# A change to a kernel

A Trainium2 kernel in Tile for eight cores. Each change is traced through the code before it is run; then its result is given, and at the end why.

## The inputs

From the reference program:

~~~python
kernel_name = 'mk_flamingo_gated_d1_seqx_r4_173103'
~~~

The reference program's inputs, by name, type and shape, before any split over the cores:

~~~text
x: bfloat16 [32, 112, 256]
ctx_1024: bfloat16 [32, 375, 256]
g_xattn: bfloat16 [1]
g_ffn: bfloat16 [1]
L0_xattn_Wq: bfloat16 [64, 256]
L0_xattn_bq: bfloat16 [64]
L0_xattn_Wk: bfloat16 [64, 256]
L0_xattn_bk: bfloat16 [64]
L0_xattn_Wv: bfloat16 [256, 256]
L0_xattn_bv: bfloat16 [256]
L0_ffn_Wr: bfloat16 [256, 8]
L0_ffn_norm_w: bfloat16 [8, 256]
L0_ffn_Wg: bfloat16 [8, 256, 512]
L0_ffn_Wu: bfloat16 [8, 256, 512]
L0_ffn_Wd: bfloat16 [8, 512, 256]
L0_ffn_f_norm: bfloat16 [256]
L0_ffn_fWg: bfloat16 [256, 128]
L0_ffn_fWu: bfloat16 [256, 128]
L0_ffn_fWd: bfloat16 [128, 256]
~~~

## The kernel

This version passes the check below.

~~~python
from concourse import mybir
import concourse.bass as bass
from concourse.replica_groups import get_cc_xor_peer_info
import ml_dtypes
import numpy as np
ACT = mybir.ActivationFunctionType
OP = mybir.AluOpType
AX = mybir.AxisListType
F32 = mybir.dt.float32
BF = mybir.dt.bfloat16
I32 = mybir.dt.int32
NB, S, D, SK, E, F = 4, 112, 256, 375, 8, 512
T = NB * S
KJ, KP = 3, 125
CAP = 1024.0
SLOTS = 16
LAG = 3
GROUPS = [list(range(8))]
def input_shard_spec():
    ax = ("core_a", "core_b", "hbm")
    return {"x": (ax, None, None), "ctx_1024": (ax, None, None)}
def _consts():
    b = np.zeros((128, 128 + 112 + 32 + 3 + 32 + 64), np.float32)
    b[:, :128] = np.eye(128)
    b[:112, 128:240] = np.triu(np.ones((112, 112)), 1)
    b[:32, 240:272] = np.tril(np.ones((32, 32)), -1)
    i = np.arange(32)
    b[:32, 272:275] = np.stack([i % 8, i // 8, i + 1], 1)
    b[:, 275:307] = 31 - np.arange(32)
    b[:, 307:371] = (np.arange(8)[None, :] < np.arange(8)[:, None]).astype(np.float32).reshape(-1)
    return b.astype(ml_dtypes.bfloat16)
def kernel(tc, ins, outs):
    nc = tc.nc
    out = outs[0]
    pid = nc.gpsimd.partition_id()
    v, a, g, t, sy = nc.vector, nc.scalar, nc.gpsimd, nc.tensor, nc.sync
    cb_np = _consts()
    cb_d = nc.inline_tensor(cb_np, name="cbf")
    with tc.sbuf_pool(name="c", bufs=1) as cp, tc.sbuf_pool(name="w", bufs=2) as wp, tc.psum_pool(
        name="ps", bufs=1
    ) as pp:
        def psA(shape, dt=F32):
            return pp.tile(shape, dt, tag="A", bufs=2, name="psA")
        def psB(shape, dt=F32):
            return pp.tile(shape, dt, tag="B", bufs=2, name="psB")
        def psT(shape, dt=BF):
            return pp.tile(shape, dt, tag="T", bufs=2, name="pT")
        def psTf(shape):
            return psT(shape, F32)
        xs = cp.tile([S, NB, D], BF, name="xs")
        cb = cp.tile([128, cb_np.shape[1]], BF, name="cb")
        ctx = cp.tile([KP, NB, KJ, D], BF, name="ctx")
        wqk = cp.tile([64, 2, D], BF, name="wqk")
        bqk = cp.tile([64, 2], BF, name="bqk")
        wv = cp.tile([128, 2, D], BF, name="wv")
        bvb = cp.tile([KP, D], BF, name="bvb")
        gg = cp.tile([128, 2], BF, name="gg")
        wr = cp.tile([128, 2, E], BF, name="wr")
        nw9 = cp.tile([9, D], BF, name="nw9")
        fg = cp.tile([128, 2, 128], BF, name="fg")
        fu = cp.tile([128, 2, 128], BF, name="fu")
        fd = cp.tile([128, D], BF, name="fd")
        def load_ctx(b):
            sy.dma_start(out=ctx[:, b], in_=ins["ctx_1024"][b].rearrange("(p j) d -> p j d", j=KJ))
        sy.dma_start(out=xs[:], in_=ins["x"][:].rearrange("b s d -> s b d"))
        a.dma_start(out=cb[:], in_=cb_d[:, :])
        load_ctx(0)
        a.dma_start(out=wqk[:, 1, :], in_=ins["L0_xattn_Wk"][:, :])
        sy.dma_start(out=wqk[:, 0, :], in_=ins["L0_xattn_Wq"][:, :])
        load_ctx(1)
        g.dma_start(out=gg[:, 0:1], in_=ins["g_xattn"][:].partition_broadcast(128))
        g.dma_start(out=bqk[:, 1:2], in_=ins["L0_xattn_bk"][:].unsqueeze(1))
        g.dma_start(out=bqk[:, 0:1], in_=ins["L0_xattn_bq"][:].unsqueeze(1))
        load_ctx(2)
        load_ctx(3)
        g.dma_start(out=gg[:, 1:2], in_=ins["g_ffn"][:].partition_broadcast(128))
        wgu = cp.tile([128, E, 2048], BF, name="wgu")
        wd = cp.tile([128, E, 1024], BF, name="wd")
        wgu5 = wgu[:].rearrange("p e (k g f) -> p e k g f", k=2, g=2)
        sides = [
            lambda: sy.dma_start(out=wv[:], in_=ins["L0_xattn_Wv"][:].rearrange("(k p) d -> p k d", p=128)),
            lambda: sy.dma_start(out=bvb[:], in_=ins["L0_xattn_bv"][:].partition_broadcast(KP)),
            lambda: sy.dma_start(out=nw9[0:8, :], in_=ins["L0_ffn_norm_w"][:, :]),
            lambda: sy.dma_start(out=nw9[8:9, :], in_=ins["L0_ffn_f_norm"][:].unsqueeze(0)),
            lambda: sy.dma_start(out=wr[:], in_=ins["L0_ffn_Wr"][:].rearrange("(p k) e -> p k e", k=2)),
            lambda: sy.dma_start(out=fg[:], in_=ins["L0_ffn_fWg"][:].rearrange("(p k) f -> p k f", k=2)),
            lambda: sy.dma_start(out=fu[:], in_=ins["L0_ffn_fWu"][:].rearrange("(p k) f -> p k f", k=2)),
            lambda: sy.dma_start(out=fd[:], in_=ins["L0_ffn_fWd"][:, :]),
        ]
        for e in range(E):
            for gu, w in ((0, "Wg"), (1, "Wu")):
                if sides:
                    sides.pop(0)()
                sy.dma_start(out=wgu5[:, e, :, gu, :], in_=ins[f"L0_ffn_{w}"][e].rearrange("(p k) f -> p k f", k=2))
        for e in range(E):
            sy.dma_start(out=wd[:, e].rearrange("p (f d) -> p f d", f=4), in_=ins["L0_ffn_Wd"][e].rearrange("(k p) f -> p k f", p=128))
        ident = cb[:, 0:128]
        lt = cb[:S, 128:240]
        lt32 = cb[:32, 240:272]
        desc = cb[:32, 272:275]
        iota = cb[:32, 275:307]
        rlt = cb[:S, 307:371].rearrange("p (a b) -> p a b", a=8)
        ones = cp.tile([S, 128], BF, name="ones")
        pw = cp.tile([S, 2], F32, name="pw")
        ev = cp.tile([S, 2, 2], F32, name="ev")
        y = pp.tile([S, NB, D], F32, name="y")
        yflat = y[:].rearrange("p b d -> p (b d)")
        dm = cp.tile([128, 384], BF, name="dm")
        v.memset(dm[:], 0.0)
        v.memset(ones[:], 1.0)
        v.memset(pw[:], -0.5)
        for i, c in enumerate((1.0, 1.0 + 1e-6, 1e-5, 1e-11)):
            v.memset(ev[:, i // 2, i % 2 : i % 2 + 1], c)
        hot = cp.tile([1, 1], F32, name="hot")
        a.activation(hot[:], dm[0:1, 0:1], ACT.Sigmoid)
        def warm(n, src):
            w = src.shape[1]
            for _ in range(n):
                t.matmul(y[:, 0, 0:w], lhsT=dm[:, 0:S], rhs=src, start=True, stop=True, skip_group_check=True)
        def zero(q):
            t.matmul(yflat[:, q * 512 : (q + 1) * 512], lhsT=dm[:, 0:S], rhs=dm[:, 0:1].to_broadcast([128, 512]), start=True, stop=False, skip_group_check=True)
        def pad():
            t.matmul(y[:, 1, 0:256], lhsT=dm[:, 0:S], rhs=dm[:, 128:384], start=False, stop=False, skip_group_check=True)
        warm(16, dm[:, 128:384])
        with tc.manual_schedule(engines={mybir.EngineType.PE, mybir.EngineType.Activation, mybir.EngineType.DVE, mybir.EngineType.Pool}):
            st = cp.tile([S, NB, 6], F32, name="st")
            mv = cp.tile([S, NB, 2], F32, name="mv")
            rs = cp.tile([S, NB], F32, name="rs")
            xn = cp.tile([S, NB, D], BF, name="xn")
            wqkT = cp.tile([128, 2, 2, 64], BF, name="wqkT")
            ctxT = cp.tile([128, NB, 2, SK], BF, name="ctxT")
            kT = cp.tile([64, NB, SK], BF, name="kT")
            bqf = cp.tile([64, 2], F32, name="bqf")
            xnT = cp.tile([128, 2, T], BF, name="xnT")
            qT = cp.tile([64, T], BF, name="qT")
            tg = cp.tile([128, 2], F32, name="tg")
            wvT = cp.tile([128, 2, D], BF, name="wvT")
            nwT = cp.tile([128, 2, 9], F32, name="nwT")
            sg = cp.tile([KP, NB, KJ, S], BF, name="sg")
            sgs = cp.tile([KP, NB, S], BF, name="sgs")
            uT = cp.tile([128, NB, 2, S], BF, name="uT")
            x1 = cp.tile([S, NB, D], F32, name="x1")
            st2 = cp.tile([S, NB, 6], F32, name="st2")
            mv2 = cp.tile([S, NB, 2], F32, name="mv2")
            sc = cp.tile([S, NB, 2], F32, name="sc")
            h = cp.tile([S, NB, D], BF, name="h")
            hT = cp.tile([128, 2, NB, S], BF, name="hT")
            hf = cp.tile([128, 2, NB, S], BF, name="hf")
            L = cp.tile([S, NB, E], F32, name="L")
            ir = cp.tile([S, NB], F32, name="ir")
            hb = cp.tile([S, NB], F32, name="hb")
            m8 = cp.tile([S, NB, 8], F32, name="m8")
            def ctx_t(b, ps, copy):
                pt = ps([128, 2, KJ, 126], BF)
                for k in range(2):
                    for j in range(KJ):
                        t.transpose(pt[:, k, j, 0:KP], ctx[:, b, j, k * 128 : (k + 1) * 128], ident[:KP, :KP])
                copy(ctxT[:, b].rearrange("p k (j c) -> p k j c", j=KJ), pt[:, :, :, 0:KP])
            def kproj(b, ps, e=None):
                pk = ps([64, SK])
                for k in range(2):
                    t.matmul(pk[:], lhsT=wqkT[:, 1, k, :], rhs=ctxT[:, b, k, :], start=k == 0, stop=k == 1)
                if e is v:
                    v.tensor_scalar(kT[:, b, :], pk[:], bqf[:, 1:2], None, OP.add)
                else:
                    a.activation(kT[:, b, :], pk[:], ACT.Identity, bias=bqf[:, 1:2])
            for q in (0, 2):
                for b in (q, q + 1):
                    v.bn_stats(st[:, b], xs[:, b])
                for b in (q, q + 1):
                    v.bn_aggr(mv[:, b], st[:, b])
                v.tensor_scalar(rs[:, q : q + 2], mv[:, q : q + 2, 1], 1e-5, None, OP.add)
                g.tensor_tensor(rs[:, q : q + 2], rs[:, q : q + 2], pw[:], OP.pow)
                if q == 0:
                    g.tensor_copy(bqf[:], bqk[:])
            def xn_norm(q):
                for b in (q, q + 1):
                    v.tensor_scalar(xn[:, b], xs[:, b], mv[:, b, 0:1], rs[:, b : b + 1], OP.subtract, OP.mult)
            def xn_t(q, ps, copy):
                pt = ps([128, 2, 2 * S], BF)
                for b in range(2):
                    for k in range(2):
                        t.transpose(pt[:, k, b * S : (b + 1) * S], xn[:, q + b, k * 128 : (k + 1) * 128], ident[:S, :S])
                copy(xnT[:, :, q * S : (q + 2) * S], pt[:])
            def qproj(q, ps):
                pq = ps([64, 2 * S])
                r = slice(q * S, (q + 2) * S)
                for k in range(2):
                    t.matmul(pq[:], lhsT=wqkT[:, 0, k, :], rhs=xnT[:, k, r], start=k == 0, stop=k == 1)
                if q:
                    a.activation(qT[:, r], pq[:], ACT.Identity, bias=bqf[:, 0:1])
                else:
                    v.tensor_scalar(qT[:, r], pq[:], bqf[:, 0:1], None, OP.add)
            def scores(b):
                pz = (psA if b % 2 else psB)([KP, KJ, S])
                for j in range(KJ):
                    t.matmul(pz[:, j, :], lhsT=kT[:, b, j * KP : (j + 1) * KP], rhs=qT[:, b * S : (b + 1) * S], start=True, stop=True, skip_group_check=True)
                a.activation(sg[:, b], pz[:], ACT.Sigmoid, scale=0.125)
                g.tensor_tensor(sgs[:, b], sg[:, b, 0], sg[:, b, 1], OP.add)
                g.tensor_tensor(sgs[:, b], sgs[:, b], sg[:, b, 2], OP.add)
            ctx_t(0, psB, a.copy)
            pt = psT([128, 2, 2, 64])
            for i in (1, 0):
                for k in range(2):
                    t.transpose(pt[:, i, k, :], wqk[:, i, k * 128 : (k + 1) * 128], ident[:64, :64])
            v.tensor_copy(wqkT[:], pt[:])
            xn_norm(0)
            warm(2, dm[:, 128:384])
            ctx_t(1, psA, v.tensor_copy)
            xn_t(0, psB, v.tensor_copy)
            xn_norm(2)
            kproj(0, psTf)
            ctx_t(2, psA, v.tensor_copy)
            qproj(0, psB)
            xn_t(2, psT, a.copy)
            ctx_t(3, psT, v.tensor_copy)
            scores(0)
            a.activation(tg[:], gg[:], ACT.Tanh)
            g.tensor_scalar(bvb[:], bvb[:], tg[:KP, 0:1], None, OP.mult)
            kproj(1, psA)
            qproj(2, psTf)
            kproj(2, psTf, v)
            scores(1)
            px = []
            def attend(b):
                pu = psT([128, 2, S], F32)
                for k in range(2):
                    for j in range(KJ):
                        t.matmul(pu[:, k, :], lhsT=ctx[:, b, j, k * 128 : (k + 1) * 128], rhs=sg[:, b, j, :], start=(k == 0 and j == 0), stop=j == KJ - 1, skip_group_check=True)
                if b < 2:
                    v.tensor_scalar(uT[:, b], pu[:], tg[:, 0:1], None, OP.mult)
                else:
                    a.activation(uT[:, b], pu[:], ACT.Copy, scale=tg[:, 0:1])
            def project(b):
                p = (psA if b % 2 else psB)([S, D])
                px.append(p)
                t.matmul(p[:], lhsT=ident[:S, :S], rhs=xs[:, b], start=True, stop=False)
                t.matmul(p[:], lhsT=sgs[:, b], rhs=bvb[:], start=False, stop=False)
                for k in range(2):
                    t.matmul(p[:], lhsT=uT[:, b, k, :], rhs=wvT[:, k, :], start=False, stop=k == 1)
            def stats(b):
                v.bn_stats(st2[:, b], px[b][:])
                v.bn_aggr(mv2[:, b], st2[:, b])
                v.scalar_tensor_tensor(sc[:, b], ev[:, 0], mv2[:, b, 1:2], ev[:, 1], OP.mult, OP.add)
                g.tensor_tensor(sc[:, b], sc[:, b], pw[:], OP.pow)
            def norm(b):
                if b < 2:
                    v.scalar_tensor_tensor(hb[:, b : b + 1], mv2[:, b, 0:1], -1.0, sc[:, b, 1:2], OP.mult, OP.mult)
                    a.activation(h[:, b], px[b][:], ACT.Identity, scale=sc[:, b, 1:2], bias=hb[:, b : b + 1])
                else:
                    v.tensor_scalar(h[:, b], px[b][:], mv2[:, b, 0:1], sc[:, b, 1:2], OP.subtract, OP.mult)
            def turn(lo, hi, copy):
                p = psT([128, 2, hi - lo, S])
                for b in range(lo, hi):
                    if b > lo:
                        zero(0)
                        zero(1)
                    for k in range(2):
                        t.transpose(p[:, k, b - lo, :], h[:, b].rearrange("p (d k) -> p k d", k=2)[:, k], ident[:S, :S])
                copy(hT[:, :, lo:hi], p[:])
            kproj(3, psA, v)
            scores(2)
            attend(0)
            pt = psT([128, 2, D])
            for k in range(2):
                for o in range(2):
                    t.transpose(pt[:, k, o * 128 : (o + 1) * 128], wv[:, o, k * 128 : (k + 1) * 128], ident[:])
            v.tensor_copy(wvT[:], pt[:])
            scores(3)
            attend(1)
            project(0)
            attend(2)
            project(1)
            stats(0)
            attend(3)
            project(2)
            stats(1)
            project(3)
            norm(0)
            stats(2)
            norm(1)
            stats(3)
            zero(0)
            pt = psT([128, 2, 10])
            for k in range(2):
                t.transpose(pt[:, k, 0:9], nw9[:].rearrange("p (d k) -> p k d", k=2)[:, k], ident[:9, :9])
            v.tensor_copy(nwT[:], pt[:, :, 0:9])
            norm(2)
            turn(0, 2, a.copy)
            zero(0)
            zero(1)
            a.copy(x1[:, 0], px[0][:])
            a.copy(x1[:, 1], px[1][:])
            norm(3)
            def fall_h(q):
                for k in range(2):
                    v.tensor_scalar(hf[:, k, q : q + 2], hT[:, k, q : q + 2], nwT[:, k, 8:9], None, OP.mult)
            fall_h(0)
            turn(2, 3, a.copy)
            v.reciprocal(ir[:], sc[:, :, 1])
            v.tensor_tensor(ir[:], sc[:, :, 0], ir[:], OP.mult)
            zero(0)
            zero(1)
            a.copy(x1[:, 2], px[2][:])
            a.copy(x1[:, 3], px[3][:])
            pfg = psA([128, T])
            pfu = psB([128, T])
            def fall_gu(i):
                for k in range(2):
                    t.matmul((pfg, pfu)[i][:], lhsT=(fg, fu)[i][:, k, :], rhs=hf[:, k].rearrange("p b s -> p (b s)"), start=k == 0, stop=k == 1)
            pl = psT([S, NB, E], F32)
            turn(3, 4, v.tensor_copy)
            for b in range(NB):
                if b == NB - 1:
                    zero(0)
                for k in range(2):
                    t.matmul(pl[:, b], lhsT=hT[:, k, b, :], rhs=wr[:, k, :], start=k == 0, stop=k == 1, skip_group_check=True)
            fall_h(2)
            pad()
            fall_gu(0)
            fall_gu(1)
            v.tensor_tensor(L[:], pl[:], ir[:].unsqueeze(2).to_broadcast([S, NB, E]), OP.mult)
            for b in range(NB):
                v.max(m8[:, b], L[:, b])
            mask = cp.tile([S, NB, E], BF, name="mask")
            dl = cp.tile([S, NB, E], F32, name="dl")
            s1 = cp.tile([S, NB, E], F32, name="s1")
            s2 = cp.tile([S, NB, E], F32, name="s2")
            sm = cp.tile([S, NB], F32, name="sm")
            wz = cp.tile([S, 33], F32, name="wz")
            wt = wz[:, 1:33].rearrange("p (b e) -> p b e", b=NB)
            ws = cp.tile([S, NB], F32, name="ws")
            fl = cp.tile([32, 2], F32, name="fl")
            flb = cp.tile([32, 1], BF, name="flb")
            oh = cp.tile([32, 32], BF, name="oh")
            mine = cp.tile([128, E], F32, name="mine")
            every = cp.tile([128, 8, E], F32, name="every")
            loc = cp.tile([S, NB, E], F32, name="loc")
            par = cp.tile([1, 32, 3], I32, name="par")
            cnt = cp.tile([1, 1], I32, name="cnt")
            why = "the list holds only constants of desc, and zeros"
            def load_v(s):
                _, (er, br, wc) = nc.values_load_multi_w_load_instructions(s, engines=[mybir.EngineType.DVE], min_val=0, max_val=32, skip_runtime_bounds_check_because=why)
                er = nc.s_assert_within(er, 0, E - 1, skip_runtime_bounds_check_because=why)
                br = nc.s_assert_within(br, 0, NB - 1, skip_runtime_bounds_check_because=why)
                return er, br, wc
            def load_t(s):
                _, (ep, bp) = nc.values_load_multi_w_load_instructions(s, engines=[mybir.EngineType.PE], min_val=0, max_val=7, skip_runtime_bounds_check_because=why)
                return ep, nc.s_assert_within(bp, 0, NB - 1, skip_runtime_bounds_check_because=why)
            v.tensor_tensor(mask[:], L[:], m8[:, :, 1:2].to_broadcast([S, NB, E]), OP.is_ge)
            v.tensor_tensor(dl[:], L[:], m8[:, :, 0:1].to_broadcast([S, NB, E]), OP.subtract)
            a.activation(s1[:], dl[:], ACT.Sigmoid)
            a.activation(s2[:], dl[:], ACT.Sigmoid, scale=-1.0)
            pc = psT([32, 1], F32)
            t.matmul(pc[:], lhsT=mask[:].rearrange("p b e -> p (b e)"), rhs=ones[:, 0:1], start=True, stop=True)
            ptt = psT([128, E], F32)
            for b in range(NB):
                t.matmul(ptt[:], lhsT=ones[:], rhs=mask[:, b, :], start=b == 0, stop=b == NB - 1)
            v.tensor_scalar(flb[:], pc[:], 0.5, None, OP.is_ge)
            v.tensor_copy(fl[:, 0:1], flb[:])
            pad()
            pc = psT([32, 1], F32)
            t.matmul(pc[:], lhsT=lt32, rhs=flb[:], start=True, stop=True)
            v.tensor_copy(mine[:], ptt[:])
            v.tensor_copy(fl[:, 1:2], pc[:])
            v.reciprocal(s2[:], s2[:])
            v.tensor_scalar(oh[:], iota, fl[:, 1:2], fl[:, 0:1], OP.is_equal, OP.mult)
            pcn = psB([S, NB, E])
            t.matmul(pcn[:].rearrange("p b e -> p (b e)"), lhsT=lt, rhs=mask[:].rearrange("p b e -> p (b e)"), start=True, stop=False, skip_group_check=True)
            for b in range(NB - 1):
                n = NB - 1 - b
                t.matmul(pcn[:, b + 1 :, :], lhsT=ones[:, :S], rhs=mask[:, b : b + 1, :].to_broadcast([S, n, E]), start=False, stop=b == NB - 2, skip_group_check=True)
            with tc.collective(replica_groups=GROUPS, shared_outs=[every[:]], sems=1, stream="cnt") as cc:
                inc = cc.remote_dma_broadcast_einops(every[:], mine[:], remote_sem=cc.sems[0], repeat="R p f -> S p R f")
                cc.wait_inc(cc.sems[0], inc, acquire=[every[:]])
            v.tensor_copy(loc[:], pcn[:])
            v.tensor_tensor(s1[:], s1[:], s2[:], OP.mult)
            zero(1)
            zero(0)
            pc = psT([1, 4, 32], F32)
            for q in range(3):
                t.matmul(pc[:, q, :], lhsT=desc[:, q : q + 1], rhs=oh[:], start=True, stop=True, skip_group_check=True)
            t.matmul(pc[:, 3, 0:1], lhsT=flb[:], rhs=ones[:32, 0:1], start=True, stop=True, skip_group_check=True)
            v.tensor_copy(par[:].rearrange("p s q -> p q s"), pc[:, 0:3, :])
            def load_four(e):
                four = par[0:1, 32 - SLOTS : 36 - SLOTS, 0:3].rearrange("p s q -> p (s q)")
                _, r = nc.values_load_multi_w_load_instructions(four, engines=[e], min_val=0, max_val=32, skip_runtime_bounds_check_because=why)
                return [(nc.s_assert_within(r[q], 0, E - 1, skip_runtime_bounds_check_because=why), nc.s_assert_within(r[q + 1], 0, NB - 1, skip_runtime_bounds_check_because=why), r[q + 2]) for q in (0, 3, 6, 9)]
            first_t = load_four(mybir.EngineType.PE)
            first = load_four(mybir.EngineType.DVE)
            t.matmul(yflat[:, 0:32], lhsT=dm[:, 0:S], rhs=wgu[:, :, 0:2048:512], start=True, stop=False, skip_group_check=True)
            live = {}
            def scale(u):
                er, br, wc = first[u] if u < 4 else load_v(par[0:1, 32 - SLOTS + u, 0:3])
                hs = wp.tile([128, 2, S], BF, name="hs", bufs=3)
                scaled(er, br, hs)
                live[u] = wc, hs
            def scaled(er, br, hs):
                for k in range(2):
                    i = v.tensor_scalar(hs[:, k, :], hT[:, k, bass.ds(br, 1), :].rearrange("p b s -> p (b s)"), nwT[:, k, bass.ds(er, 1)], None, OP.mult)
                return i
            scale(0)
            scale(1)
            v.tensor_copy(cnt[:], pc[:, 3, 0:1])
            v.memset(wz[:, 0:1], 0.0)
            v.tensor_reduce(sm[:], s1[:], AX.X, OP.add)
            v.tensor_tensor(s1[:], s1[:], mask[:], OP.mult)
            v.reciprocal(sm[:], sm[:])
            v.tensor_tensor(wt, s1[:], sm[:].unsqueeze(2).to_broadcast([S, NB, E]), OP.mult)
            v.tensor_reduce(ws[:], wt, AX.X, OP.add)
            def prepare(b):
                g.tensor_scalar(pre[:, b], x1[:, b], cA[:, b : b + 1], cB[:, b : b + 1], OP.mult, OP.add)
                g.tensor_scalar(fb[:, b], fb[:, b], ko[:, b : b + 1], None, OP.mult)
                g.tensor_tensor(pre[:, b], fb[:, b], pre[:, b], OP.add)
            def finish(b):
                v.scalar_tensor_tensor(ot[:S, b], y[:, b], kg[:, b : b + 1], pre[:, b], OP.mult, OP.add)
                for arm in tc.SwitchCoreId([mybir.EngineType.Pool], n=128):
                    r = arm.logical % 8
                    if r:
                        to = get_cc_xor_peer_info(arm.logical, r)
                        cc.remote_dma(all_o[b][:, r], ot[:, b], remote_sem=cc.sems[b], pid=to.peer_pid, routing_id=to.peer_routing_id, dma_engine_mask=to.peer_dma_mask)
                    else:
                        if b == 0:
                            cc.wait_entry_barrier(synchronizes=[])
                        total = sum(get_cc_xor_peer_info(arm.logical ^ q, q).peer_dma_mask.bit_count() for q in range(1, 8))
                        cc.wait_inc(cc.sems[b], total, acquire=[all_o[b][:]])
                sy.dma_start(out=out[b], in_=ot[:S, b])
                sy.dma_start(out=out[:, :, :].rearrange("(r b) s d -> b s r d", b=NB)[b, :, 1:8], in_=all_o[b][:S, 1:8])
            gf = cp.tile([128, T], BF, name="gf")
            uf = cp.tile([128, T], BF, name="uf")
            af = cp.tile([128, NB, S], BF, name="af")
            a.activation(gf[:], pfg[:], ACT.Gelu)
            a.copy(uf[:], pfu[:])
            g.tensor_tensor(af[:].rearrange("p b s -> p (b s)"), gf[:], uf[:], OP.mult)
            pre = cp.tile([S, NB, D], F32, name="pre")
            ot = cp.tile([128, NB, D], BF, name="ot")
            g.memset(ot[96:128], 0.0)
            all_o = [cp.tile([128, 8, D], BF, name=f"all_o{b}") for b in range(NB)]
            for b in range(NB):
                for r in range(1, 8):
                    g.memset(all_o[b][:, r], 0.0)
            ko = cp.tile([S, NB], F32, name="ko")
            kg = cp.tile([S, NB], F32, name="kg")
            cA = cp.tile([S, NB], F32, name="cA")
            cB = cp.tile([S, NB], F32, name="cB")
            def coefficients():
                rl = cp.tile([S, 8], F32, name="rl")
                g.tensor_copy(rl[:].unsqueeze(1), rlt[:, bass.ds(pid, 1), :])
                bs = cp.tile([S, E, 8], F32, name="bs")
                g.tensor_tensor(bs[:], every[:S].rearrange("p r e -> p e r"), rl[:].unsqueeze(1).to_broadcast([S, E, 8]), OP.mult)
                for n in (4, 2, 1):
                    g.tensor_tensor(bs[:, :, 0:n], bs[:, :, 0:n], bs[:, :, n : 2 * n], OP.add)
                g.tensor_tensor(loc[:], loc[:], bs[:, :, 0].unsqueeze(1).to_broadcast([S, NB, E]), OP.add)
                g.tensor_scalar(loc[:], loc[:], CAP, None, OP.is_ge)
                g.tensor_tensor(loc[:], loc[:], mask[:], OP.mult)
                for n in (4, 2, 1):
                    g.tensor_tensor(loc[:, :, 0:n], loc[:, :, 0:n], loc[:, :, n : 2 * n], OP.add)
                g.tensor_scalar(ko[:], loc[:, :, 0], 0.5, tg[:S, 1:2], OP.is_ge, OP.mult)
                g.tensor_scalar(kg[:], ko[:], tg[:S, 1:2], -1.0, OP.subtract, OP.mult)
                g.tensor_tensor(cA[:], kg[:], ws[:], OP.mult)
                g.tensor_scalar(cA[:], cA[:], tg[:S, 1:2], None, OP.add)
                g.tensor_tensor(cA[:], cA[:], sc[:, :, 0], OP.mult)
                g.tensor_tensor(cB[:], cA[:], mv2[:, :, 0], OP.mult)
                g.tensor_scalar(cB[:], cB[:], -1.0, None, OP.mult)
                g.tensor_scalar(cA[:], cA[:], 1.0, None, OP.add)
            fb = cp.tile([S, NB, D], BF, name="fb")
            def fall_down(q):
                pf = psT([S, 2, D], F32)
                for b in (q, q + 1):
                    t.matmul(pf[:, b - q], lhsT=af[:, b, :], rhs=fd[:], start=True, stop=True, skip_group_check=True)
                a.copy(fb[:, q : q + 2], pf[:])
                for b in (q, q + 1):
                    prepare(b)
            def more():
                nblk = nc.values_load(cnt[0:1, 0:1], min_val=0, max_val=32, skip_runtime_bounds_check_because=why)
                x = tc.alloc_semaphore("more")
                pg, pu, pt = psA([S, F]), psB([S, F]), psT([128, 4, S])
                hs, gt, at, aT = (wp.tile(sh, BF, name=n + "m", bufs=1) for n, sh in (("hs", [128, 2, S]), ("gt", [S, F]), ("at", [S, 4, 128]), ("aT", [128, 4, S])))
                ends = (mybir.EngineType.PE, mybir.EngineType.Activation, mybir.EngineType.DVE)
                with tc.If(nblk > SLOTS):
                    with tc.tile_critical(name="more"):
                        with nc.Fori(SLOTS, nblk, engines=ends) as i:
                            i = nc.s_assert_within(i, SLOTS, 31, skip_runtime_bounds_check_because=why)
                            c = (i - SLOTS) * 6
                            er, br, wc = load_v(par[0:1, bass.ds(31 - i, 1), 0:3])
                            ep, bp = load_t(par[0:1, bass.ds(31 - i, 1), 0:2])
                            v.wait_ge(x, c)
                            scaled(er, br, hs).then_inc(x, 1)
                            t.wait_ge(x, c + 1)
                            for gu, dst in ((0, pg), (1, pu)):
                                for k in range(2):
                                    mm = t.matmul(dst[:], lhsT=hs[:, k, :], rhs=wgu[:, bass.ds(ep, 1), (k * 2 + gu) * F : (k * 2 + gu + 1) * F], start=k == 0, stop=k == 1)
                            mm.then_inc(x, 1)
                            a.wait_ge(x, c + 2)
                            a.activation(gt[:], pg[:], ACT.Gelu).then_inc(x, 1)
                            v.wait_ge(x, c + 3)
                            v.scalar_tensor_tensor(at[:].rearrange("p f c -> p (f c)"), gt[:], wz[:, bass.ds(wc, 1)], pu[:], OP.mult, OP.mult).then_inc(x, 1)
                            t.wait_ge(x, c + 4)
                            for f in range(4):
                                mm = t.transpose(pt[:, f, :], at[:, f, :], ident[:S, :S])
                            mm.then_inc(x, 1)
                            a.wait_ge(x, c + 5)
                            a.copy(aT[:], pt[:]).then_inc(x, 1)
                            t.wait_ge(x, c + 6)
                            for f in range(4):
                                t.matmul(y[:, bass.ds(bp, 1), :], lhsT=aT[:, f, :], rhs=wd[:, bass.ds(ep, 1), f * D : (f + 1) * D], start=False, stop=False, skip_group_check=True)
            def blocks():
                ends = [SLOTS - 7, SLOTS - 5, SLOTS - 3]
                done = [0]
                def downs(s):
                    for _ in range(2):
                        if LAG <= s and done[0] <= s - 2:
                            ep, bp, aT = live[done[0]]
                            for f in range(4):
                                t.matmul(y[:, bass.ds(bp, 1), :], lhsT=aT[:, f, :], rhs=wd[:, bass.ds(ep, 1), f * D : (f + 1) * D], start=False, stop=False, skip_group_check=True)
                            if done[0] in ends[:2]:
                                finish(ends.index(done[0]))
                            done[0] += 1
                def turns(s):
                    if 0 <= s - 1 < SLOTS:
                        ep, bp, at = live[s - 1]
                        pt = psT([128, 4, S])
                        aT = wp.tile([128, 4, S], BF, name="aT", bufs=LAG + 2)
                        n = 1 if s < SLOTS else 2
                        for i in range(n):
                            if i:
                                pt = psT([128, 4, S])
                            c = slice(i * 4 // n, (i + 1) * 4 // n)
                            for f in range(4)[c]:
                                t.transpose(pt[:, f, :], at[:, f, :], ident[:S, :S])
                            a.copy(aT[:, c], pt[:, c])
                        live[s - 1] = ep, bp, aT
                    downs(s)
                following = first_t[0][:2]
                for s in range(SLOTS + 2):
                    if 1 < s + 1 < SLOTS:
                        scale(s + 1)
                    if s < SLOTS:
                        wc, hs = live[s]
                        ep, bp = following
                        pg = psA([S, F])
                        pu = psB([S, F])
                        for gu, dst in ((0, pg), (1, pu)):
                            for k in range(2):
                                t.matmul(dst[:], lhsT=hs[:, k, :], rhs=wgu[:, bass.ds(ep, 1), (k * 2 + gu) * F : (k * 2 + gu + 1) * F], start=k == 0, stop=k == 1)
                        if s < 3:
                            following = first_t[s + 1][:2]
                        elif s + 1 < SLOTS:
                            following = load_t(par[0:1, 33 - SLOTS + s, 0:2])
                        gt = wp.tile([S, F], BF, name="gt", bufs=3)
                        at = wp.tile([S, 4, 128], BF, name="at", bufs=3)
                        n = 1 if s < SLOTS - 1 else 2
                        for i in range(n):
                            c = slice(i * F // n, (i + 1) * F // n)
                            a.activation(gt[:, c], pg[:, c], ACT.Gelu)
                            v.scalar_tensor_tensor(at[:].rearrange("p f c -> p (f c)")[:, c], gt[:, c], wz[:, bass.ds(wc, 1)], pu[:, c], OP.mult, OP.mult)
                        live[s] = ep, bp, at
                    turns(s)
                    if s == SLOTS - 1:
                        finish(NB - 2)
                    if s in (4, 5):
                        fall_down(2 * s - 8)
                    if s == 6:
                        more()
            coefficients()
            with tc.collective(replica_groups=GROUPS, shared_outs=[o[:] for o in all_o], sems=NB, stream="out") as cc:
                blocks()
                finish(NB - 1)
~~~

## The check

Each version is built for the chip and then run in the instruction-level simulator with its race detector on. The run must end, and the outputs must be finite and agree with the reference within bounds. A version can fail by a data race, a semaphore race, a deadlock, NaN or inf, wrong values, a read of memory that it has not written, or a refusal by the build. The simulator fills memory that was never written with NaN and refuses most reads of bytes that still belong to an earlier tile. Tile gives a tile its slot at its first write; tiles of one tag take their slots in the order in which the code first writes them, while other ready work may be reordered; a deadlock over slots is found when the kernel is built.

## Change 1, to the kernel above

~~~diff
--- before.py
+++ after.py
@@ -351,6 +351,7 @@
             v.tensor_tensor(dl[:], L[:], m8[:, :, 0:1].to_broadcast([S, NB, E]), OP.subtract)
             a.activation(s1[:], dl[:], ACT.Sigmoid)
             a.activation(s2[:], dl[:], ACT.Sigmoid, scale=-1.0)
+            g.tensor_tensor(s1[:], s1[:], s2[:], OP.divide)
             pc = psT([32, 1], F32)
             t.matmul(pc[:], lhsT=mask[:].rearrange("p b e -> p (b e)"), rhs=ones[:, 0:1], start=True, stop=True)
             ptt = psT([128, E], F32)
@@ -363,7 +364,6 @@
             t.matmul(pc[:], lhsT=lt32, rhs=flb[:], start=True, stop=True)
             v.tensor_copy(mine[:], ptt[:])
             v.tensor_copy(fl[:, 1:2], pc[:])
-            v.reciprocal(s2[:], s2[:])
             v.tensor_scalar(oh[:], iota, fl[:, 1:2], fl[:, 0:1], OP.is_equal, OP.mult)
             pcn = psB([S, NB, E])
             t.matmul(pcn[:].rearrange("p b e -> p (b e)"), lhsT=lt, rhs=mask[:].rearrange("p b e -> p (b e)"), start=True, stop=False, skip_group_check=True)
@@ -373,8 +373,7 @@
             with tc.collective(replica_groups=GROUPS, shared_outs=[every[:]], sems=1, stream="cnt") as cc:
                 inc = cc.remote_dma_broadcast_einops(every[:], mine[:], remote_sem=cc.sems[0], repeat="R p f -> S p R f")
                 cc.wait_inc(cc.sems[0], inc, acquire=[every[:]])
-            v.tensor_copy(loc[:], pcn[:])
-            v.tensor_tensor(s1[:], s1[:], s2[:], OP.mult)
+            a.copy(loc[:], pcn[:])
             zero(1)
             zero(0)
             pc = psT([1, 4, 32], F32)
~~~

### Trace

1. Hunk 1 adds `g.tensor_tensor(s1[:], s1[:], s2[:], OP.divide)` on Pool, touching `s1`, `s2` (SBUF F32, [112, 4, 8]).
Hunk 2 removes `v.reciprocal(s2[:], s2[:])` from DVE.
Hunk 3 replaces `v.tensor_copy(loc[:], pcn[:])` with `a.copy(loc[:], pcn[:])` (PSUM tag B to SBUF), and removes `v.tensor_tensor(s1[:], s1[:], s2[:], OP.mult)`. No pool, tag, shape or semaphore declaration changes.

2. Who writes the divide's operands before it reads them? `a.activation(s1[:], dl[:], ACT.Sigmoid)` and `a.activation(s2[:], dl[:], ACT.Sigmoid, scale=-1.0)` stand directly above and cover both tiles whole. The crossing from ACT to Pool is between tracked tile accesses, so Tile emits the wait. The input is never raw memory.

3. Is the value the same? With d = `dl`, s1/s2 = sigmoid(d)/sigmoid(-d) = e^d. Before, the reciprocal of s2 times s1 gave the same. `dl` is L minus the row maximum, so d <= 0, and s2 lies between 0.5 and 1. For d = 0 the quotient is 1; for d = -3 it is about 0.0474/0.9526 = 0.0498; for very negative d it tends to 0. No zero divisor arises, and `sm` includes the maximum's 1, so `v.reciprocal(sm[:], sm[:])` stays finite. Only rounding differs.

4. Does a later reader still expect the reciprocal in `s2`, or an untouched `s1`? After the hunk `s2` has no reader. `s1` is read next by `v.tensor_reduce(sm[:], s1[:], AX.X, OP.add)`, then overwritten by `v.tensor_tensor(s1[:], s1[:], mask[:], OP.mult)`. Both follow the Pool write through a tracked dependency, so one multiplication by e^d remains and none is lost.

5. Is the operand form legal on Pool? All three operands are SBUF F32 with equal shapes starting at partition 0, so the Trainium skill's ban on GpSimd touching PSUM is not involved. The ALU op is divide; Pool already runs `OP.pow` in `tensor_tensor` here with SBUF F32 operands, which shows floating ops beyond add and multiply reach that instruction, though it does not prove divide. The Trainium skill does not say whether divide is accepted there. A small residual risk of refusal stays.

6. Can Pool stall? Pool is manually scheduled, so the divide precedes the count collective's `remote_dma_broadcast_einops` and `wait_inc`. It waits for two sigmoids, which wait for DVE's `dl`; DVE's instructions up to `dl` need nothing from the collective. The divide therefore finishes before Pool blocks at `wait_inc` on peers. DVE's `tensor_reduce` needs only the divide's completion, so it is not tied to the peers. Each core reaches its broadcast after the same finite chain.

7. `loc` now comes from ACT. ACT's order becomes sigmoid, sigmoid, copy of `pcn`, Gelu of `pfg`, copy of `pfu`. The copy waits for four matmuls: one with `lt` and three from the loop b = 0, 1, 2, widths 3, 2, 1. These need `mask`, constants, and a B slot. Does any of them wait on a later ACT instruction?
Tag B is first written in the order px[0], px[2], `pfu`, `pcn`, then pu for s = 0, 1. Two slots mean `pfu` replaces px[0] and `pcn` replaces px[2]. The last px[2] reader, `a.copy(x1[:, 2], px[2][:])`, is earlier on ACT. PE before `pcn` waits on `flb` from DVE, which waits on `mask` and `pc`. No edge returns to ACT's later work.

8. Slot release afterwards: pu(0) needs the `pcn` reader, now ACT's copy, which precedes the `uf` copy, and pu(1) needs `a.copy(uf[:], pfu[:])`. Both stand before ACT's first `gt` Gelu in `blocks()`. In a middle trip and at s = 15 the rotation is A/B as before, with no further use of `pcn`.

9. Does ACT's read collide with other engines on a bank? Two live tiles never share a bank; PE's neighbouring `zero(1)` and `zero(0)` hit y's banks, and DVE's neighbours read `ptt` and `pc` in T. PE's `pcn` writes are ordered before the copy, and pu(0) after it.

10. `loc` readers: `g.tensor_tensor(loc[:], loc[:], bs..., OP.add)` in `coefficients()` is the first, on Pool, after ACT's full write of [112, 4, 8]. The counts are at most 447, and a Copy into F32 keeps them whole against `CAP` 1024. This closes as an ordinary ACT-to-Pool dependency.

11. Weighing: no race, cycle, unwritten read or value change was found. The riskiest new access is Pool's in-place divide on `s1`; it is closed by the two sigmoids before it and DVE's tracked `tensor_reduce` after it. The remaining doubt is acceptance of divide on that engine. The forecast is a pass.

Verdict before the run: it passes the check (chance of passing: 83 in 100).

### Result

The version was refused by the build.

~~~text
AssertionError: tensor_tensor on nc.gpsimd: divide with in0 dt.float32, in1 dt.float32 and out dt.float32 has no Pool-engine datapath: with a floating-point out the Pool engine runs only pow, or add, subtract and mult on floating-point inputs (neuron-cc: NCC_IBIR766 "the Pool engine only supports pow/add/subtract/mult for float TensorTensor", or NCC_IXCG966 / NCC_IXCG083 when in0 is a 32- or 64-bit integer); use nc.vector.tensor_tensor
~~~

## Trying a fix

The build refuses a `tensor_tensor` with `divide` on `nc.gpsimd`, its two inputs and its output being float32. The only such line is the change's `g.tensor_tensor(s1[:], s1[:], s2[:], OP.divide)`; no other printed line uses `OP.divide`. Step 5 left this open, taking the accepted `OP.pow` as a sign, but the message limits a floating-point output on Pool to pow, add, subtract and mult. The repair has to supply s1/s2 from those. Raising `s2` to the power -1 and multiplying `s1` by it gives the same value, since `s2` lies between 0.5 and 1. The message offers `nc.vector.tensor_tensor`, but the change took this arithmetic off DVE, so both steps stay on Pool. The exponent is a new tile `mo` of the operands' shape, because `pw` holds -0.5.

~~~diff
--- before.py
+++ after.py
@@ -103,4 +103,5 @@
         ones = cp.tile([S, 128], BF, name="ones")
         pw = cp.tile([S, 2], F32, name="pw")
+        mo = cp.tile([S, NB, E], F32, name="mo")
         ev = cp.tile([S, 2, 2], F32, name="ev")
         y = pp.tile([S, NB, D], F32, name="y")
@@ -110,4 +111,5 @@
         v.memset(ones[:], 1.0)
         v.memset(pw[:], -0.5)
+        v.memset(mo[:], -1.0)
         for i, c in enumerate((1.0, 1.0 + 1e-6, 1e-5, 1e-11)):
             v.memset(ev[:, i // 2, i % 2 : i % 2 + 1], c)
@@ -352,5 +354,6 @@
             a.activation(s1[:], dl[:], ACT.Sigmoid)
             a.activation(s2[:], dl[:], ACT.Sigmoid, scale=-1.0)
-            g.tensor_tensor(s1[:], s1[:], s2[:], OP.divide)
+            g.tensor_tensor(s2[:], s2[:], mo[:], OP.pow)
+            g.tensor_tensor(s1[:], s1[:], s2[:], OP.mult)
             pc = psT([32, 1], F32)
             t.matmul(pc[:], lhsT=mask[:].rearrange("p b e -> p (b e)"), rhs=ones[:, 0:1], start=True, stop=True)
~~~

Both Pool instructions now use operations the message allows, on float32 tiles of one shape starting at partition 0. `mo` is written whole by DVE and costs 4 x 8 x 4 = 128 bytes per partition. The waits are those of the divide, plus tracked ones on `mo` and `s2`, so no cycle is added. What remains is small: SBUF space, the rounding of pow, and a fault of the moved `loc` copy that the refusal could have hidden. Chance of passing: 92 in 100.

The patched version passed the check.

The run confirms that the build accepts `OP.pow` and `OP.mult` here and that the values agree within bounds; it ran in the simulator, not on a chip. The patch cures the fault for the check. It keeps the arithmetic off DVE and the `loc` copy on ACT, and gives up the single Pool instruction: there are now two, plus the tile `mo` and its memset on DVE. The `loc` copy was not tested alone.

## Why change 1 failed

The deciding rule comes from the build's message: which ALU operations a Pool `tensor_tensor` with a floating-point out may use is a fixed list, and the builder applies it as the instruction is made. Values, order and slots are never reached. Before the change, `v.reciprocal(s2[:], s2[:])` and a `v.tensor_tensor` with `OP.mult` did this work on DVE, so no Pool rule touched it.

On a chip. The build refuses this version, so no program exists and nothing reaches a chip.

The trace in hindsight. Step 5 weighed its evidence wrongly. It took `OP.pow` as a sign that "floating ops beyond add and multiply reach that instruction", granted that this "does not prove divide", and yet left acceptance open as only "a small residual risk"; step 11 then forecast a pass. One working operation says nothing about another. The passing kernel's Pool `tensor_tensor` calls use only `OP.add`, `OP.mult` and `OP.pow`, which made divide an unproven operation deserving more weight, although the printed code alone does not state the list that excludes it.

Step 6 says that "Pool blocks at `wait_inc` on peers". That is false: by default `cc.wait_inc` only declares a coming count and holds no engine; this core's later accesses to `every` wait for it. Its conclusion, that the divide cannot be held up by peers, is unaffected. Steps 7 to 10, on the `loc` copy and its slots, agree with the patched version passing, which keeps `a.copy(loc[:], pcn[:])`.

To carry over. When a change moves arithmetic to a Pool `tensor_tensor` with a floating-point out, check the ALU operation itself: by the message only pow, or add, subtract and mult on floating-point inputs, are accepted. Another unusual operation passing there is no evidence for a new one.
